# A change to a kernel

A Trainium2 kernel in raw Bass. Each change is traced through the code before it is run; then its result is given, and at the end why.

## The inputs

From the reference program:

~~~python
kernel_name = 'mk_gps_d2_gnn_r16_e1eab3'
~~~

The reference program's inputs, by name, type and shape:

~~~text
x: float32 [3125, 256]
src: int32 [50000]
dst: int32 [50000]
edge_weight: float32 [50000]
L0_gnn_W1: float32 [256, 256]
L0_gnn_b1: float32 [256]
L0_gnn_W2: float32 [256, 256]
L0_gnn_b2: float32 [256]
L0_mix_w_qkv: float32 [768, 256, 5]
L0_mix_bn_gamma: float32 [768]
L0_mix_bn_beta: float32 [768]
L0_mix_w_dw: float32 [768, 1, 5]
L0_mix_w_pw: float32 [768, 32, 1]
L0_mix_w_res: float32 [256, 512, 1]
L0_mix_b_res: float32 [256]
L0_ffn_Wr: float32 [256, 8]
L0_ffn_br: float32 [8]
L0_ffn_W1: float32 [8, 256, 512]
L0_ffn_b1: float32 [8, 512]
L0_ffn_W2: float32 [8, 512, 256]
L0_ffn_b2: float32 [8, 256]
L0_ffn_gamma: float32 [256]
L0_ffn_beta: float32 [256]
L1_gnn_W1: float32 [256, 1024]
L1_gnn_b1: float32 [1024]
L1_gnn_W2: float32 [1024, 256]
L1_gnn_b2: float32 [256]
L1_mix_kln_weight: float32 [8, 1, 32]
L1_mix_kln_bias: float32 [8, 1, 32]
L1_mix_vln_weight: float32 [8, 1, 32]
L1_mix_vln_bias: float32 [8, 1, 32]
L1_ffn_gate_w: float32 [256, 16]
L1_ffn_gate_b: float32 [16]
L1_ffn_w1: float32 [16, 256, 512]
L1_ffn_b1: float32 [16, 512]
L1_ffn_w2: float32 [16, 512, 256]
L1_ffn_b2: float32 [16, 256]
L1_ffn_gamma: float32 [256]
L1_ffn_beta: float32 [256]
~~~

## The kernel

This version passes the check below. Parts that the changes do not touch are left out, as marked.

~~~python
import math
from contextlib import ExitStack
import numpy as np
import concourse.bass as bass
from concourse import mybir
F32 = mybir.dt.float32
I32 = mybir.dt.int32
U32 = mybir.dt.uint32
BF16 = mybir.dt.bfloat16
ALU = mybir.AluOpType
ACT = mybir.ActivationFunctionType
AX = mybir.AxisListType
ds = bass.ds
P = 128
N = 3125
D = 256
KD = D // P
E = 50000
U = 5
T = -(-N // P)
NP = T * P
NI = T // U
TAIL = N - (T - 1) * P
assert T % U == 0
C = 4
GE = C * P
B = 4
G = -(-E // (GE * B)) * B
GB = G // B
W = 80
MAXR = -(-N // W)
NA = NP + P
BIG = 16384.0
LN = ("l0", "f0", "l1", "f1")
COPIES = ("l0", "f0", "f1")
COPIED = 2
CH = U * P
HALF = CH // 2
NCH = NP // CH
TD = 3 * D
KQ = TD // P
# ... lines 42 to 44 left out
TOPK = 2
TILES1 = (TOPK * N + E1 * (P - 1)) // P
PAIRS = -(-TILES1 // 2)
SLOTS = 2 * PAIRS * P
HC = 32
HEADS = D // HC
CAPACITY = float(math.ceil(N * 1.25 / E0))
MAXNORM = float(np.float32(1.0 - 1e-5))
ATANH_MAX = math.atanh(MAXNORM)
TINY = 1e-30
class Asked:
    def __init__(self, engine, asked, answered):
        self.engine, self.asked, self.answered, self.n = engine, asked, answered, 0
    def ask(self, instruction):
        self.n += 1
        instruction.then_inc(self.asked, 1)
        self.engine.wait_ge(self.answered, self.n)
    def take(self):
        self.n += 1
        self.engine.wait_ge(self.asked, self.n)
    def give(self, instruction):
        instruction.then_inc(self.answered, 1)
class Chain:
    def __init__(self, engine, semaphore):
        self.engine, self.semaphore = engine, semaphore
        self.before, self.n, self.base = 0, 0, None
    def __call__(self, instruction):
        instruction.then_inc(self.semaphore, 1)
        self.n += 1
        at = self.before + self.n
        self.engine.wait_ge(self.semaphore, at if self.base is None else self.base + at)
    def enter(self, i, per):
        self.before, self.n, self.per, self.base = self.before + self.n, 0, per, i * per
    def leave(self, times):
        assert self.n == self.per, (self.n, self.per)
        self.before, self.n, self.base = self.before + self.per * times, 0, None
def kernel_body(nc, A, out):
    with ExitStack() as ctx:
        def sb(name, shape, dt=F32):
            return ctx.enter_context(nc.sbuf_tensor(name, shape, dt))
        semaphores = {}
        def S(name):
            if name not in semaphores:
                semaphores[name] = ctx.enter_context(nc.semaphore(name))
            return semaphores[name]
        X = sb("X", [P, T, D])
        big = sb("big", [P, KD * NP + (KD + 1) * NA])
        XNT = big[:, 0:KD * NP].rearrange("p (k n) -> p k n", k=KD)
        ACC = big[:, KD * NP:KD * NP + (KD + 1) * NA].rearrange("p (k n) -> p k n", k=KD + 1)
        MB = sb("MB", [P, T, D])
        ident = sb("ident", [P, P])
        iota = sb("iota", [P, W])
        ones = sb("ones", [P, P])
# ... lines 98 to 100 left out
        before = sb("before", [P, P])
        pcol = sb("pcol", [P, 2])
        tables = sb("tables", [P, 4, (G + 1) * C])
        def table(k):
            return tables[:, k, :].rearrange("p (g c) -> p g c", c=C)
# ... lines 106 to 125 left out
        NWORK = 20640
        work = sb("work", [P, NWORK])
        PS = ctx.enter_context(nc.psum_tensor("PS", [P, 8, 512], F32))
        xn_dram = nc.dram_tensor("xn_table", (NP, D), F32).ap()
        xe_dram = nc.dram_tensor("expert_rows", (SLOTS + TOPK * P, D), F32).ap()
        xs_dram = nc.dram_tensor("xs_table", (NP, D), F32).ap()
        def areas(*sizes, start=0):
            at, found = start, []
            for n in sizes:
                found.append(work[:, at:at + n])
                at += n
            assert at <= NWORK, at
            return found
        def v3(ap, b):
            return ap.rearrange("p (a b) -> p a b", b=b)
# ... lines 141 to 144 left out
        GATHER = B * C * D + 3 * C * W
        xb = v3(gflat[:, 0:U * D], D)
        hb = v3(gflat[:, U * D:2 * U * D], D)
        mflat = MB[:, :, :].rearrange("p t d -> p (t d)")
# ... lines 149 to 166 left out
        Y = v3(areas(T * D, start=GATHER)[0], D)
# ... lines 168 to 170 left out
        f0w1_, f0w2_, f0h_, f0b1_, f0row_, gb0_, f0r_ = areas(
            TOPK * KD * F0, TOPK * 4 * D, TOPK * 4 * CH, TOPK * 4, 3 * D, 2 * D, 200, start=GATHER)
        f0w1 = f0w1_.rearrange("p (e k f) -> p e k f", e=TOPK, k=KD)
        f0w2 = f0w2_.rearrange("p (e k f) -> p e k f", e=TOPK, k=4)
# ... lines 175 to 179 left out
        wexp = f0r_[:, 122:124]
        g1w1_, g1w2_, g1h_, g1b1_, g1row_, kvp_, vwb_, kwc_, z_, = areas(
            KD * HID1, 8 * D, 8 * CH, 8, D, 4 * D, 2 * D, 8, 4 * D, start=GATHER)
# ... lines 183 to 185 left out
        kv = v3(kvp_[:, 0:D], P)
        kt1, kt2 = v3(kvp_[:, D:2 * D], P), v3(kvp_[:, 2 * D:3 * D], P)
        vwb, vbb = v3(vwb_[:, 0:D], P), v3(vwb_[:, D:2 * D], P)
        stg1 = gflat[:, 0:U * D].rearrange("p (u k n) -> p u k n", u=U, k=KD)
# ... lines 190 to 200 left out
        NTILE = 2 * PAIRS
# ... lines 202 to 220 left out
        def stage_end(eng, k):
            eng.drain().then_inc(S("stages"), 1)
            eng.wait_ge(S("stages"), 5 * k)
        def col(ap, t):
            return ap[:, ds(t, 1)]
        def tile_of(ap, t):
            return ap[:, ds(t, 1), :].rearrange("p a b -> p (a b)")
        def row(ap):
            return ap.rearrange("(a n) -> a n", a=1)
        full_groups, last_group = E // GE, E % GE
        def tiles_stats(src, i):
            nc.vector.sem_inc(S("dve_seen"), 1)
            for u in range(U):
                ins = nc.vector.bn_stats(tile_of(st, i * U + u), tile_of(src, i * U + u))
            return ins
        def ln_stats(v, ch, root, eps):
            for t in range(T):
                ins = nc.vector.bn_aggr(mv[:, t, :], st[:, t, :])
            ch(ins)
            root.ask(nc.vector.tensor_scalar(rs[:, :], mv[:, :, 1], eps, None, ALU.add))
            ch(nc.vector.reciprocal(rs[:, :], rs[:, :]))
            ch(nc.vector.scalar_tensor_tensor(out=nm[:, :], in0=mv[:, :, 0], scalar=-1.0, in1=rs[:, :],
                                              op0=ALU.mult, op1=ALU.mult))
        def root_of(fn, ap, scale=1.0):
            fn.take()
            fn.give(nc.scalar.activation(ap, ap, ACT.Sqrt, scale=scale))
        def ln_tiles_dve(v, s, scaled=None, extra=None):
            with v.Fori(0, NI) as i:
                for u in range(U):
                    t = i * U + u
                    v.wait_ge(S("ln_tp"), LN.index(s) * (T + U) + t + 1)
                    if s != "l1" and u < COPIED:
                        v.wait_ge(S("ln_mb"), COPIES.index(s) * (NI + 1) * COPIED + i * COPIED + u + 1)
                    nc.vector.tensor_scalar(xb[:, u, :], tile_of(X, t), col(rs, t), col(nm, t),
                                            ALU.mult, ALU.add).then_inc(S("ln_xb"), 1)
# ... lines 256 to 261 left out
        def ln_tiles_pe(pe, s, scaled=False, after=None):
            if s == "f0":
                nc.tensor.matmul(PS[:, 7, 0:KD], zeros[:, :], ident[:, 0:KD], start=True, stop=False, skip_group_check=True)
            nc.tensor.sem_inc(S("ln_tp"), U)
            with pe.Fori(0, NI) as i:
                for u in range(U):
                    t = i * U + u
                    pe.wait_ge(S("ln_xb"), LN.index(s) * T + t + 1)
                    pe.wait_ge(S("ln_free"), LN.index(s) * (T + U) + t + 1)
                    for k in range(KD):
                        ins = nc.tensor.transpose(PS[:, u, k * P:(k + 1) * P], xb[:, u, k * P:(k + 1) * P], ident[:, :])
                    if s == "f0":
                        for m in range(KD):
                            ins = nc.tensor.matmul(PS[:, 7, m:m + 1], xb[:, u, m * P:(m + 1) * P], ones[:, 0:1],
                                                   start=False, stop=False, skip_group_check=True)
                    if scaled:
                        pe.wait_ge(S(s + "_hb"), t + 1)
                        for k in range(KD):
                            ins = nc.tensor.transpose(PS[:, u, D + k * P:D + (k + 1) * P],
                                                      hb[:, u, k * P:(k + 1) * P], ident[:, :])
                        for m in range(KD):
                            nc.tensor.matmul(PS[:, 5 + m, 0:D], hb[:, u, m * P:(m + 1) * P], hb[:, u, :],
                                             start=False, stop=False, skip_group_check=True)
                            ins = nc.tensor.matmul(PS[:, 7, m:m + 1], hb[:, u, m * P:(m + 1) * P], ones[:, 0:1],
                                                   start=False, stop=False, skip_group_check=True)
                    ins.then_inc(S("ln_tp"), 1)
                if after is not None:
                    for u in range(U):
                        after(i, u, i * U + u)
        def ln_tiles_pool(pool, s):
            nc.gpsimd.sem_inc(S("ln_mb"), COPIED)
            with pool.Fori(0, NI) as i:
                for u in range(COPIED):
                    pool.wait_ge(S("ln_xb"), LN.index(s) * T + i * U + u + 1)
                    pool.sem_inc(S("idxs_seen"), 1)
                    nc.gpsimd.tensor_copy(tile_of(MB, i * U + u), xb[:, u, :]).then_inc(S("ln_mb"), 1)
        def ln_tiles_act(act, s, scaled=False):
            nc.scalar.sem_inc(S("ln_free"), U)
            act.wait_ge(S("norms"), ("l0", "f0", "l1", "f1").index(s) + 1)
            by, plus = (sc[:, 0, :], sc[:, 1, :]) if s == "l1" else (rs, nm)
            with act.Fori(0, NI) as i:
                for u in range(0 if s == "l1" else COPIED, U):
                    t = i * U + u
                    nc.scalar.activation(tile_of(MB, t), tile_of(X, t), ACT.Identity, bias=col(plus, t),
                                         scale=col(by, t)).then_inc(S("ln_mb_act"), 1)
                for u in range(U):
                    t = i * U + u
# ... lines 309 to 313 left out
        def table_store(sp, s, dram):
            with sp.Fori(0, NI) as i:
                if s == "l1":
                    sp.wait_ge(S("ln_mb_act"), 2 * NI * (U - COPIED) + i * U + U)
                else:
                    sp.wait_ge(S("ln_mb_act"), (i + 1) * (U - COPIED))
                    sp.wait_ge(S("ln_mb"), COPIES.index(s) * (NI + 1) * COPIED + i * COPIED + 2 * COPIED)
                sp.dma_start(dram.rearrange("(t p) d -> p t d", p=P)[:, ds(i * U, U), :],
                             MB[:, ds(i * U, U), :]).then_inc(S(s + "_table"), 16)
            sp.wait_ge(S(s + "_table"), 16 * NI)
        def gather_pool(pool, s, dram, r, b):
            for q in range(B):
                n = r * G + b * B + q
                nxt = (q + 1) % B
                pool.wait_ge(S(f"{s}_rows{nxt}"), (r * GB + b + (q + 1) // B) * (16 * C))
                nc.gpsimd.tensor_copy(idxs[:, nxt, :], tile_of(idx, b * B + q + 1)).then_inc(S(s + "_idxs"), 1)
                pool.wait_ge(S(s + "_sum"), n + 1)
                pool.wait_ge(S(s + "_idxs"), n + r + 1)
                nc.gpsimd.sem_inc(S("idxs_seen"), 1)
                for j in range(C):
                    nc.gpsimd.indirect_dma_start(
                        out=gath[:, q, j, :], out_offset=None, in_=dram,
                        in_offset=bass.IndirectOffsetOnAxis(ap=idxs[:, q, j:j + 1], axis=0),
                    ).then_inc(S(f"{s}_rows{q}"), 16)
        def first_indices(pool, s, r):
            if not isinstance(r, int):
                pool.wait_ge(S(s + "_idxs"), r * (G + 1))
                pool.sem_inc(S("idxs_seen"), 1)
            nc.gpsimd.tensor_copy(idxs[:, 0, :], tile_of(idx, 0)).then_inc(S(s + "_idxs"), 1)
        def gather_pe(pe, s, r, b, q, degrees):
            n = r * G + b * B + q
            h = q % 2
            pe.wait_ge(S(s + "_oh"), r * (G + 1) + b * B + q + 1)
            pe.wait_ge(S(f"{s}_rows{q}"), (r * GB + b + 1) * (16 * C))
            pe.wait_ge(S(s + "_added"), n + 1)
            for k in range(KD):
                for j in range(C):
                    ins = nc.tensor.matmul(PS[:, 5 + h, k * W:(k + 1) * W], gath[:, q, j, k * P:(k + 1) * P],
                                           oh[:, h, j, :], start=j == 0, stop=j == C - 1)
            if degrees:
                for j in range(C):
                    ins = nc.tensor.matmul(PS[:, 5 + h, KD * W:(KD + 1) * W], ones16[:, :], oh16[:, h, j, :],
                                           start=j == 0, stop=j == C - 1)
            ins.then_inc(S(s + "_sum"), 1)
        def windows(s, g, h, weighted):
            for j in range(C):
                at = rel[:, ds(g, 1), j:j + 1].rearrange("p a c -> p (a c)")
                wt_j = ewt[:, ds(g, 1), j:j + 1].rearrange("p a c -> p (a c)")
                if weighted:
                    nc.vector.tensor_scalar(oh16[:, h, j, :], iota[:, :], at, None, ALU.is_equal)
                    ins = nc.vector.tensor_scalar(oh[:, h, j, :], iota[:, :], at, wt_j, ALU.is_equal, ALU.mult)
                else:
                    ins = nc.vector.tensor_scalar(oh[:, h, j, :], iota[:, :], at, None, ALU.is_equal)
            ins.then_inc(S(s + "_oh"), 1)
        def gather_dve(v, s, r, b, q, weighted, step=None):
            g = b * B + q
            planes = KD + 1 if weighted else KD
            windows(s, g + 1, (q + 1) % 2, weighted)
            if step:
                step(b, q)
            v.wait_ge(S(s + "_sum"), r * G + g + 1 + B)
            start = v.value_load(base[0:1, ds(g, 1)], min_val=0, max_val=N)
            into = ACC[:, 0:planes, ds(start, W)]
            nc.vector.tensor_tensor(into, into, v3(PS[:, 5 + q % 2, 0:planes * W], W), ALU.add)\
                .then_inc(S(s + "_added"), 1)
            v.wait_ge(S(s + "_added"), r * G + g + 1 + 2)
        def next_round(v, s, r):
            nc.vector.tensor_scalar(rel[:, 0:G, :], rel[:, 0:G, :], -float(W), None, ALU.add)\
                .then_inc(S(s + "_round"), 1)
            nc.vector.tensor_scalar(base[:, :], base[:, :], float(W), float(N), ALU.add, ALU.min)\
                .then_inc(S(s + "_round"), 1)
            v.wait_ge(S(s + "_round"), r * 2 + 2)
        def gather_pool_all(pool, s, dram):
            first_indices(pool, s, 0)
            with pool.Fori(0, GB) as b:
                gather_pool(pool, s, dram, 0, b)
            more = pool.value_load(rounds[0:1, 0:1], min_val=1, max_val=MAXR)
            with pool.If(more > 1):
                with pool.Fori(1, more) as r:
                    first_indices(pool, s, r)
                    with pool.Fori(0, GB) as b:
                        gather_pool(pool, s, dram, r, b)
        def gather_pe_all(pe, s, degrees, step):
            nc.tensor.sem_inc(S(s + "_sum"), B)
            with pe.Fori(0, GB) as b:
                for q in range(B):
                    gather_pe(pe, s, 0, b, q, degrees)
                    step(b, q)
            more = pe.value_load(rounds[0:1, 0:1], min_val=1, max_val=MAXR)
            with pe.If(more > 1):
                with pe.Fori(1, more) as r:
                    with pe.Fori(0, GB) as b:
                        for q in range(B):
                            gather_pe(pe, s, r, b, q, degrees)
        def gather_dve_all(v, s, weighted, step):
            nc.vector.sem_inc(S(s + "_added"), 2)
            windows(s, 0, 0, weighted)
            with v.Fori(0, GB) as b:
                for q in range(B):
                    gather_dve(v, s, 0, b, q, weighted, step)
            next_round(v, s, 0)
            more = v.value_load(rounds[0:1, 0:1], min_val=1, max_val=MAXR)
            with v.If(more > 1):
                with v.Fori(1, more) as r:
                    windows(s, 0, 0, weighted)
                    with v.Fori(0, GB) as b:
                        for q in range(B):
                            gather_dve(v, s, r, b, q, weighted)
                    next_round(v, s, r)
        def slot(u):
            return PS[:, u % 4, 0:D]
        def slot_free(t, u):
            return t + 1 + {0: 4, 4: 1}.get(u, 0)
        def bank(u):
            return PS[:, u, 0:D]
        def up_pe(pe, s, c, weights, rhs, at0, units):
            for m, w in enumerate(weights):
                for h in range(2):
                    n = m * 2 + h
                    pe.wait_ge(S(s + "_upfree"), at0 + n + 1)
                    for k in range(KD):
                        ins = nc.tensor.matmul(PS[:, 4 + n % 4, 0:HALF], w[k], rhs(k, c * CH + h * HALF),
                                               start=k == 0, stop=k == KD - 1)
                    ins.then_inc(S(s + "_up"), 1)
        def up_act(act, s, c, units, at0, func, bias, into):
            for m in range(units // 2):
                for h in range(2):
                    n = m * 2 + h
                    act.wait_ge(S(s + "_up"), at0 + n + 1)
                    nc.scalar.activation(into(m)[:, h * HALF:(h + 1) * HALF], PS[:, 4 + n % 4, 0:HALF], func,
                                         bias=bias(m)).then_inc(S(s + "_upfree"), 1)
        def root_act(act, base, i):
            act.wait_ge(S("ln_var"), base + i + 1)
            nc.scalar.activation(rs5[:, :], rs5[:, :], ACT.Sqrt).then_inc(S("ln_root"), 1)
        def epilogue_act(act, base, i):
            root_act(act, base, i)
            act.wait_ge(S("ln_scale"), base + i + 1)
            act.sem_inc(S("act_seen"), 1)
            for u in range(U):
                ins = nc.scalar.activation(tile_of(MB, i * U + u), tile_of(MB, i * U + u), ACT.Identity,
                                           bias=nm5[:, u:u + 1], scale=rs5[:, u:u + 1])
            ins.then_inc(S("mbn"), 1)
        def epilogue_dve(v, ch, base, i, gb, last):
            v.sem_inc(S("dve_seen"), 1)
            for u in range(U):
                ins = nc.vector.bn_stats(st5[:, u, :], tile_of(MB, i * U + u))
            ch(ins)
            v.sem_inc(S("dve_seen"), 1)
            for u in range(U):
                ins = nc.vector.bn_aggr(mv5[:, u, :], st5[:, u, :])
            ch(ins)
            nc.vector.tensor_scalar(rs5[:, :], mv5[:, :, 1], 1e-5, None, ALU.add).then_inc(S("ln_var"), 1)
            v.wait_ge(S("ln_root"), base + i + 1)
            ch(nc.vector.reciprocal(rs5[:, :], rs5[:, :]))
            nc.vector.scalar_tensor_tensor(out=nm5[:, :], in0=mv5[:, :, 0], scalar=-1.0, in1=rs5[:, :],
                                           op0=ALU.mult, op1=ALU.mult).then_inc(S("ln_scale"), 1)
            v.wait_ge(S("mbn"), base + i + 1)
            mb = MB[:, ds(i * U, U), :]
            xx = X[:, ds(i * U, U), :]
            ch(nc.vector.tensor_tensor(mb, mb, gb[:, 0:1, :].to_broadcast((P, U, D)), ALU.mult))
            if last:
                ch(nc.vector.tensor_tensor(mb, mb, gb[:, 1:2, :].to_broadcast((P, U, D)), ALU.add))
            ch(nc.vector.tensor_tensor(xx, xx, mb, ALU.add))
            if last:
                v.sem_inc(S("x_final"), 1)
            else:
                ch(tiles_stats(X, i))
        EPILOGUE = 6
        @block.sync
        def _(sp):
            def load(dst, src, name):
                sp.dma_start(dst, src).then_inc(S(name), 16)
# ... lines 486 to 524 left out
            for h in range(KD):
                sp.dma_start(xe_dram.rearrange("(t p) d -> p t d", p=P)[:, :, h * P:(h + 1) * P],
                             zeros[:, :].rearrange("p (t d) -> p t d", t=1)
                             .to_broadcast((P, SLOTS // P + TOPK, P))).then_inc(S("slots_zero"), 16)
            stage_end(sp, 5)
            table_store(sp, "l1", xs_dram)
            stage_end(sp, 6)
            load(g1w1, A["g1_w1"].rearrange("(k p) o -> p k o", p=P), "w_g1")
            load(g1w2, A["g1_w2"].rearrange("(k p) o -> p k o", p=P), "w_g1")
            load(g1b1_, A["g1_b1"], "w_g1")
            load(g1row_[0:1, :], row(A["g1_b2"]), "w_g1")
            load(kwc_[:, 0:2], A["m1_kw"], "w_m1")
            load(kwc_[:, 2:4], A["m1_kb"], "w_m1")
            load(vwb_[:, 0:D], A["m1_vw"].partition_broadcast(P), "w_m1")
            load(vwb_[:, D:2 * D], A["m1_vb"].partition_broadcast(P), "w_m1")
            stage_end(sp, 7)
            stage_end(sp, 8)
            load(gate, A["f1_wg"].rearrange("(k p) e -> p k e", p=P), "w_gate")
            load(grow_[0:1, :], row(A["f1_bg"]), "w_gate")
            load(b2f[0:E1, :], A["f1_b2"], "w_gate")
            f1_w1, f1_w2 = (A[k].rearrange("e (k p) f -> p e k f", p=P) for k in ("f1_w1", "f1_w2"))
# ... lines 546 to 559 left out
            with sp.Fori(0, NI - 1) as i:
                sp.wait_ge(S("x_final"), i + 1)
                sp.dma_start(out[0:(T - U) * P, :].rearrange("(t p) d -> p t d", p=P)[:, ds(i * U, U), :],
                             X[:, ds(i * U, U), :]).then_inc(S("out"), 16)
            sp.wait_ge(S("x_final"), NI)
            sp.dma_start(out[(T - U) * P:(T - 1) * P, :].rearrange("(t p) d -> p t d", p=P),
                         X[:, T - U:T - 1, :]).then_inc(S("out"), 16)
            sp.dma_start(out[(T - 1) * P:N, :], X[0:TAIL, T - 1, :]).then_inc(S("out"), 16)
            sp.wait_ge(S("out"), 16 * (NI + 1))
        @block.gpsimd
        def _(pool):
# ... lines 571 to 586 left out
            pool.wait_ge(S("consts"), 6)
            nc.gpsimd.memset(ones[:, :], 1.0).then_inc(S("consts"), 1)
            nc.gpsimd.memset(zeros[:, :], 0.0).then_inc(S("consts"), 1)
            nc.gpsimd.memset(ones16[:, :], 1.0).then_inc(S("consts"), 1)
# ... lines 591 to 600 left out
            nc.gpsimd.memset(idx[:, G, :], 0).then_inc(S("consts"), 1)
            nc.gpsimd.memset(ACC[:, :, :], 0.0).then_inc(S("consts"), 1)
            nc.gpsimd.memset(H0T[:, :, NP:NP + P], 0.0).then_inc(S("consts"), 1)
            stage_end(pool, 1)
            ln_tiles_pool(pool, "l0")
            stage_end(pool, 2)
            gather_pool_all(pool, "g0", xn_dram)
            stage_end(pool, 3)
            stage_end(pool, 4)
            ln_tiles_pool(pool, "f0")
            nc.gpsimd.memset(ACC[:, 0:KD, :], 0.0)
            pool.wait_ge(S("w_f0n"), 32)
            pool.wait_ge(S("ln_mb_act"), 2 * NI * (U - COPIED))
            pool.wait_ge(S("ln_xb"), 2 * T)
            with pool.Fori(0, NI) as i:
                xx = X[:, ds(i * U, U), :]
                nc.gpsimd.tensor_tensor(xx, xx, gb0[:, 1:2, :].to_broadcast((P, U, D)), ALU.add)\
                    .then_inc(S("x_beta"), 1)
            stage_end(pool, 5)
            stage_end(pool, 6)
            gather_pool_all(pool, "g1", xs_dram)
            stage_end(pool, 7)
            stage_end(pool, 8)
            ln_tiles_pool(pool, "f1")
            stage_end(pool, 9)
            pool.wait_ge(S("f1_slots"), 1)
            pool.wait_ge(S("slots_zero"), 16 * KD)
            for t in range(T):
                if t >= U:
                    pool.wait_ge(S(f"f1_rows{t % U}"), t // U * 16 * TOPK)
                for k in range(TOPK):
                    nc.gpsimd.indirect_dma_start(
                        out=xe_dram, out_offset=bass.IndirectOffsetOnAxis(ap=slots[:, k, t:t + 1], axis=0),
                        in_=MB[:, t, :], in_offset=None).then_inc(S(f"f1_rows{t % U}"), 16)
            for u in range(U):
                pool.wait_ge(S(f"f1_rows{u}"), NI * 16 * TOPK)
            nc.gpsimd.sem_inc(S("f1_scattered"), 1)
            nc.gpsimd.sem_inc(S("f1_ys_free"), 2)
# ... lines 639 to 663 left out
        def _(act):
# ... lines 665 to 676 left out
            def mixer_relu(t):
                act.wait_ge(S("mix_conv"), t + 1)
                act.wait_ge(S("mix_hh"), t + 1)
                for j in range(KQ):
                    nc.scalar.activation(hh[:, 2 + j, :], PS[:, j // 4, (j % 4) * P:(j % 4 + 1) * P], ACT.Relu,
                                         bias=bnt[:, j:j + 1], scale=bns[:, j:j + 1]).then_inc(S("mix_h"), 1)
                act.wait_ge(S("mix_h"), t * KQ + KQ)
                nc.scalar.activation(hsq, hh[:, 2:8, :], ACT.Square)
# ... lines 685 to 739 left out
            def f0_up(c):
                act.wait_ge(S("f0_dn"), c * U + U)
                for e in range(TOPK):
                    up_act(act, "f0", c, 8, c * 16 + 8 * e, ACT.Gelu,
                           lambda m: f0b1_[:, 4 * e + m:4 * e + m + 1], lambda m: f0h[:, e, m, :])
# ... lines 745 to 754 left out
            for c in range(-(-T // 4)):
                act.wait_ge(S("dinv_mm"), c + 1)
                n = min(4 * P, NP - c * 4 * P)
                nc.scalar.activation(ACC[:, KD, c * 4 * P:c * 4 * P + n], PS[:, 3 + c % 2, 0:n], ACT.Copy)\
                    .then_inc(S("dinv_row"), 1)
            with act.Fori(0, T) as t:
                act.wait_ge(S("m1_c"), t + 1)
# ... lines 762 to 766 left out
            nc.scalar.sem_inc(S("g1_upfree"), 4)
            act.wait_ge(S("w_g1"), 16 * 4)
            with act.Fori(0, NCH) as c:
                act.wait_ge(S("g1_dn"), c * U + U)
# ... lines 771 to 778 left out
            def copy_xt(n, k):
                act.wait_ge(S("f1_tx"), n + 1 + 2)
                nc.scalar.activation(xt[:, k, :, :], v3(PS[:, k, 0:D], P), ACT.Copy).then_inc(S("f1_xt"), 1)
# ... lines 782 to 797 left out
        def _(pe):
# ... lines 799 to 837 left out
            def mixer_conv(t):
                for j in range(KQ):
                    for k in range(KD):
                        ins = nc.tensor.matmul(PS[:, j // 4, (j % 4) * P:(j % 4 + 1) * P],
                                               wc[:, k, j * P:(j + 1) * P], H0T[:, k, ds(t * P, P)],
                                               start=k == 0, stop=k == KD - 1)
                ins.then_inc(S("mix_conv"), 1)
            def mixer_pe(t, q):
# ... lines 846 to 864 left out
                elif q == 3:
# ... lines 866 to 871 left out
                    pe.wait_ge(S("mix_osq"), t + 1)
                    for j in range(4):
                        ins = nc.tensor.matmul(PS[:, 7, 0:1], osq[:, j, :], ones[:, 0:1], start=j == 0, stop=j == 3)
                    ins.then_inc(S("mix_ft"), 1)
            mixer_conv(0)
            nc.tensor.sem_inc(S("mix_ft"), 1)
            gather_pe_all(pe, "g0", True, mixer_pe)
            stage_end(pe, 3)
            nc.tensor.sem_inc(S("n0_mm"), U)
            pe.wait_ge(S("w_g0"), 16 * 4)
            pe.wait_ge(S("n0_brow"), 1)
            with pe.Fori(0, NI) as i:
                for u in range(U):
                    t = i * U + u
# ... lines 886 to 896 left out
            nc.tensor.matmul(PS[:, 7, 0:KD], zeros[:, :], ident[:, 0:KD], start=False, stop=True,
                             skip_group_check=True).then_inc(S("route_mm"), 1)
            pe.wait_ge(S("f0_ysum"), 1)
            pe.wait_ge(S("w_router"), 32)
            for k in range(KD):
                ins = nc.tensor.matmul(PS[0:1, 5, 0:E0], ysum[:, k:k + 1], wr[:, k, :], start=k == 0, stop=k == KD - 1)
            ins.then_inc(S("route_mm"), 1)
            pe.wait_ge(S("routed"), 1)
            nc.tensor.matmul(PS[:, 3, 0:TOPK], ones[0:1, :], r0[0:1, 8, 0:TOPK], start=True, stop=True)\
                .then_inc(S("route_mm"), 1)
            nc.tensor.sem_inc(S("f0_dn"), U)
            pe.wait_ge(S("w_f0"), 16 * 8)
            with pe.Fori(0, NCH) as c:
                for e in range(TOPK):
                    up_pe(pe, "f0", c, [[f0w1[:, e, k, m * P:(m + 1) * P] for k in range(KD)] for m in range(4)],
                          lambda k, at: XNT[:, k, ds(at, HALF)], c * 16 + 8 * e, 8)
                pe.wait_ge(S("f0_upfree"), c * 16 + 16 + 4)
                pe.wait_ge(S("f0_w2s"), 1)
                for u in range(U):
                    pe.wait_ge(S("f0_dfree"), slot_free(c * U + u, u))
                    nc.tensor.matmul(slot(u), ones[0:1, :], f0row_[0:1, 2 * D:3 * D], start=True, stop=False)
                    for e in range(TOPK):
                        for k in range(4):
                            ins = nc.tensor.matmul(slot(u), f0h[:, e, k, u * P:(u + 1) * P], f0w2[:, e, k, :],
                                                   start=False, stop=(e, k) == (TOPK - 1, 3))
                    ins.then_inc(S("f0_dn"), 1)
            stage_end(pe, 5)
            ln_tiles_pe(pe, "l1")
            stage_end(pe, 6)
            for at in range(0, D, P):
                nc.tensor.matmul(PS[:, 0, at:at + P], zeros[:, :], ident[:, :], start=at == 0, stop=False, skip_group_check=True)
                nc.tensor.matmul(PS[:, 1, at:at + P], zeros[:, :], ident[:, :], start=at == 0, stop=False, skip_group_check=True)
            nc.tensor.matmul(PS[:, 2, 0:KD], zeros[:, :], ident[:, 0:KD], start=True, stop=False, skip_group_check=True)
            nc.tensor.sem_inc(S("m1_mm"), 1)
            pe.wait_ge(S("dinv_diag"), 1)
            for c in range(-(-T // 4)):
                if c >= 2:
                    pe.wait_ge(S("dinv_row"), c - 1)
                n = min(4 * P, NP - c * 4 * P)
                nc.tensor.matmul(PS[:, 3 + c % 2, 0:n], ones[:, :], mflat[:, c * 4 * P:c * 4 * P + n],
                                 start=True, stop=True).then_inc(S("dinv_mm"), 1)
            def mixer1_pe(t, q):
                if q == 3:
                    pe.wait_ge(S("m1_z"), t + 1)
                    for m in range(KD):
                        nc.tensor.matmul(PS[:, 0, m * P:(m + 1) * P], zb[:, m * P:(m + 1) * P], zb[:, m * P:(m + 1) * P],
                                         start=False, stop=False, skip_group_check=True)
                        nc.tensor.matmul(PS[:, 2, m:m + 1], zb[:, m * P:(m + 1) * P], ones[:, 0:1],
                                         start=False, stop=False, skip_group_check=True)
                    nc.tensor.matmul(PS[:, 1, 0:D], ones[:, :], zb[:, 0:D],
                                     start=False, stop=False, skip_group_check=True).then_inc(S("m1_mm"), 1)
            gather_pe_all(pe, "g1", False, mixer1_pe)
            for b in range(2):
                nc.tensor.matmul(PS[:, b, 0:P], zeros[:, :], ident[:, :], start=False, stop=True, skip_group_check=True)
            nc.tensor.matmul(PS[:, 2, 0:KD], zeros[:, :], ident[:, 0:KD], start=False, stop=True, skip_group_check=True)
            stage_end(pe, 7)
            nc.tensor.sem_inc(S("g1_dn"), U)
            pe.wait_ge(S("w_g1"), 16 * 4)
            pe.wait_ge(S("agg"), 1)
            with pe.Fori(0, NCH) as c:
                up_pe(pe, "g1", c, [[g1w1[:, k, m * P:(m + 1) * P] for k in range(KD)] for m in range(8)],
                      lambda k, at: ACC[:, k, ds(at, HALF)], c * 16, 16)
                pe.wait_ge(S("g1_upfree"), c * 16 + 16 + 4)
                for u in range(U):
                    pe.wait_ge(S("g1_dfree"), slot_free(c * U + u, u))
                    pe.wait_ge(S("g1_stg"), c * U + u + 1)
                    nc.tensor.matmul(slot(u), ones[0:1, :], g1row_[0:1, :], start=True, stop=False)
                    for m in range(KD):
                        nc.tensor.matmul(slot(u)[:, m * P:(m + 1) * P], stg1[:, u, m, :], kv[:, m, :], start=False, stop=False)
                    for k in range(8):
                        ins = nc.tensor.matmul(slot(u), g1h[:, k, u * P:(u + 1) * P], g1w2[:, k, :],
                                               start=False, stop=k == 7)
                    ins.then_inc(S("g1_dn"), 1)
            stage_end(pe, 8)
            nc.tensor.sem_inc(S("f1_gate"), U)
            pe.wait_ge(S("w_gate"), 48)
            def gate_pe(i, u, t):
                pe.wait_ge(S("f1_stg"), t + 1)
                ins = nc.tensor.matmul(PS[:, u, D:D + E1], ones[0:1, :], grow_[0:1, :], start=True, stop=False)
                for k in range(KD):
                    ins = nc.tensor.matmul(PS[:, u, D:D + E1], stg2[:, u, k, :], gate[:, k, :],
                                           start=False, stop=k == KD - 1)
                ins.then_inc(S("f1_gate"), 1)
            ln_tiles_pe(pe, "f1", after=gate_pe)
            pe.wait_ge(S("f1_cnt"), 1)
            nc.tensor.matmul(PS[:, 5, 0:T * E1], before[:, :], cnt_, start=True, stop=True)
            nc.tensor.matmul(PS[:, 6, 0:T * E1], ones[:, :], cnt_, start=True, stop=True).then_inc(S("f1_rank"), 1)
            stage_end(pe, 9)
            pe.wait_ge(S("w_f1"), 64)
            pe.wait_ge(S("f1_b3"), 1)
            def transpose_x(n, k):
                pe.wait_ge(S(f"f1_xs{k}"), 16 + (n - k) * 8)
                for m in range(KD):
                    ins = nc.tensor.transpose(PS[:, k, m * P:(m + 1) * P], xs[:, k, m * P:(m + 1) * P], ident[:, :])
                ins.then_inc(S("f1_tx"), 1)
# ... lines 992 to 1021 left out
        def _(v):
# ... lines 1023 to 1164 left out
            ln_tiles_dve(v, "f0")
            v.wait_ge(S("route_mm"), 1)
            nc.vector.tensor_scalar(ysum, PS[:, 7, 0:KD], 1.0 / N, None, ALU.mult).then_inc(S("f0_ysum"), 1)
            v.wait_ge(S("route_mm"), 2)
            v.wait_ge(S("w_router"), 32)
            R = lambda k, n=E0: r0[0:1, k, 0:n]
# ... lines 1171 to 1186 left out
            ch(nc.vector.reciprocal(r0[0:1, 8, 0:1], R(6, 1)))
            ch(nc.vector.tensor_tensor(r0[0:1, 8, 1:2], r0[0:1, 8, 0:1], R(2, 1), ALU.mult))
            v.sem_inc(S("routed"), 1)
            v.wait_ge(S("route_mm"), 3)
            ch(nc.vector.tensor_copy(wexp, PS[:, 3, 0:TOPK]))
            v.wait_ge(S("w_f0"), 16 * 8)
            for e in range(TOPK):
                ch(nc.vector.tensor_scalar(f0w2[:, e, :, :], f0w2[:, e, :, :], wexp[:, e:e + 1], None, ALU.mult))
            ch(nc.vector.tensor_scalar(f0row_[0:1, 2 * D:3 * D], f0row_[0:1, 0:D], wexp[0:1, 0:1], None, ALU.mult))
            ch(nc.vector.scalar_tensor_tensor(out=f0row_[0:1, 2 * D:3 * D], in0=f0row_[0:1, D:2 * D],
                                              scalar=wexp[0:1, 1:2], in1=f0row_[0:1, 2 * D:3 * D],
                                              op0=ALU.mult, op1=ALU.add))
            v.sem_inc(S("f0_w2s"), 1)
            v.wait_ge(S("ln_mb"), 2 * (NI + 1) * COPIED)
            diag = v3(gflat[:, 0:NP], P)
            eye = ident[:, :].rearrange("p (a n) -> p a n", a=1).to_broadcast((P, T, P))
            ch(nc.vector.tensor_tensor(diag, v3(ACC[:, KD, 0:NP], P), eye, ALU.mult))
            ch(nc.vector.tensor_reduce(out=dinvc[:, :], in_=diag, axis=AX.X, op=ALU.add))
            nc.vector.sem_inc(S("f0_dfree"), U)
            v.wait_ge(S("w_f0n"), 32)
            v.wait_ge(S("x_beta"), NI)
            with v.Fori(0, NCH) as c:
                for u in range(U):
                    t = c * U + u
                    v.wait_ge(S("f0_dn"), t + 1 + U)
                    nc.vector.tensor_tensor(tile_of(MB, t), tile_of(MB, t), slot(u), ALU.add)\
                        .then_inc(S("f0_dfree"), 1)
                v.wait_ge(S("f0_dfree"), c * U + 2 * U)
                ch.enter(c, EPILOGUE)
                epilogue_dve(v, ch, 0, c, gb0, False)
            ch.leave(NCH)
            stage_end(v, 5)
            nc.vector.tensor_scalar(rel[:, 0:G, :], rel0[:, :, :], 0.0, None, ALU.add)
            nc.vector.tensor_copy(base[:, :], base0[:, :])
            dinv, some = dinvc[:, :], sc[:, 2, :]
            ch(nc.vector.tensor_scalar(some, dinv, 0.0, None, ALU.is_gt))
# ... lines 1223 to 1232 left out
            def mixer1_dve(t, q):
# ... lines 1234 to 1246 left out
                elif q == 2:
# ... lines 1248 to 1254 left out
                    v.wait_ge(S("m1_r"), t * 3 + 3)
                    inv = hst[:, 3, :].rearrange("p (h a) -> p h a", a=1).to_broadcast((P, HEADS, HC))
                    nc.vector.tensor_tensor(z8, z8, inv, ALU.mult).then_inc(S("m1_z"), 1)
            spread = v3(mflat[:, 0:NP], P)
            nc.vector.tensor_tensor(spread, eye, dinvc[:, :].rearrange("p (t a) -> p t a", a=1)
                                    .to_broadcast((P, T, P)), ALU.mult).then_inc(S("dinv_diag"), 1)
            gather_dve_all(v, "g1", False, mixer1_dve)
            stage_end(v, 7)
            v.wait_ge(S("w_m1"), 64)
            for m in range(KD):
                zcol = sc[:, 2, m:m + 1]
                ch(nc.vector.tensor_copy(zcol, PS[:, 2, m:m + 1]))
                ch(nc.vector.tensor_tensor(kt1[:, m, :], vwb[:, m, :], PS[:, 0, m * P:(m + 1) * P], ALU.mult))
                ch(nc.vector.scalar_tensor_tensor(out=kt1[:, m, :], in0=vbb[:, m, :], scalar=zcol, in1=kt1[:, m, :],
                                                  op0=ALU.mult, op1=ALU.add))
                ch(nc.vector.tensor_scalar(kt1[:, m, :], kt1[:, m, :], kwc_[:, m:m + 1], None, ALU.mult))
                ch(nc.vector.tensor_tensor(kt2[:, m, :], vwb[:, m, :], PS[:, 1, m * P:(m + 1) * P], ALU.mult))
                ch(nc.vector.scalar_tensor_tensor(out=kt2[:, m, :], in0=vbb[:, m, :], scalar=float(N), in1=kt2[:, m, :],
                                                  op0=ALU.mult, op1=ALU.add))
                ch(nc.vector.scalar_tensor_tensor(out=kv[:, m, :], in0=kt2[:, m, :], scalar=kwc_[:, 2 + m:3 + m],
                                                  in1=kt1[:, m, :], op0=ALU.mult, op1=ALU.add))
                ch(nc.vector.scalar_tensor_tensor(out=kv[:, m, :], in0=kv[:, m, :], scalar=1.0 / N, in1=blockones[:, :],
                                                  op0=ALU.mult, op1=ALU.mult))
                ch(nc.vector.tensor_tensor(kv[:, m, :], kv[:, m, :], ident[:, :], ALU.add))
            for k in range(KD):
                ch(nc.vector.tensor_tensor(ACC[:, k, 0:NP], ACC[:, k, 0:NP], ACC[:, KD, 0:NP], ALU.mult))
            v.sem_inc(S("agg"), 1)
            nc.vector.sem_inc(S("g1_dfree"), U)
            with v.Fori(0, NCH) as c:
                for u in range(U):
                    t = c * U + u
                    v.wait_ge(S("g1_dn"), t + 1)
                    nc.vector.tensor_copy(stg1[:, u, :, :], XNT[:, :, ds(t * P, P)]).then_inc(S("g1_stg"), 1)
                for u in range(U):
                    t = c * U + u
# ... lines 1290 to 1299 left out
            def gate_dve(i):
                for u in range(U):
                    t = i * U + u
                    v.wait_ge(S("ln_free"), 3 * (T + U) + t + 1 + U)
                    v.wait_ge(S("f1_gate"), t + 1)
                    nc.vector.tensor_copy(stg2[:, u, :, :], XNT[:, :, ds(t * P, P)]).then_inc(S("f1_stg"), 1)
                for u in range(U):
                    t = i * U + u
                    v.wait_ge(S("f1_gate"), t + 1 + U)
                    nc.vector.tensor_copy(tile_of(lg, t), PS[:, u, D:D + E1]).then_inc(S("f1_lg"), 1)
# ... lines 1310 to 1324 left out
            def by_node(ap):
                return ap.rearrange("p (t a) -> p t a", a=1).to_broadcast((P, T, E1))
            def by_expert(ap, n=T):
                return ap.rearrange("p (a e) -> p a e", a=1).to_broadcast((P, n, E1))
# ... lines 1329 to 1380 left out
            def expert_weights(n, k):
                e = v.value_load(eji[0:1, ds(n, 1)], min_val=0, max_val=E1 - 1)
                nc.vector.tensor_copy(b1s[:, k, :], tile_of(b1t, e))
                nc.vector.tensor_copy(w1s_[:, k * KD * F1:(k + 1) * KD * F1],
                                      e_w1[:, ds(e, 1), :, :].rearrange("p a k f -> p (a k f)")).then_inc(S("f1_w"), 1)
            def pick_bias(n, k):
                nc.vector.tensor_scalar(sel[0:96, k, :], ej_[0:96, ds(n, 1)].to_broadcast((96, P)),
                                        pcol[0:96, 1:2], None, ALU.is_equal).then_inc(S("f1_sel"), 1)
# ... lines 1389 to 1407 left out
            with v.Fori(0, NI) as i:
                for k in range(TOPK):
                    for u in range(U):
                        t = i * U + u
                        if k == 0:
                            v.wait_ge(S(f"f1_rows{u}"), (NI + i + 1) * 16 * TOPK)
                        ins = nc.vector.scalar_tensor_tensor(out=tile_of(MB, t), in0=cmb[:, u, k, :],
                                                             scalar=col((p1, p2)[k], t), in1=tile_of(MB, t),
                                                             op0=ALU.mult, op1=ALU.add)
                        ins.then_inc(S("f1_cmb" if k else "f1_cmb0"), 1)
                    if k == 0:
                        v.wait_ge(S("f1_cmb0"), i * U + U)
# ... lines 1420 to 1423 left out
def kernel(**inputs):
# ... lines 1425 to 1429 left out
    def by_partition(v):
        return np.swapaxes(v.reshape(*v.shape[:-1], -1, P), -1, -2)
# ... lines 1432 to 1448 left out
    dram = {k: nc.dram_tensor(f"in_{k}", v.shape, mybir.dt.from_np(v.dtype), kind="ExternalInput").ap()
            for k, v in laid.items()}
    out = nc.dram_tensor("out_x", (N, D), F32, kind="ExternalOutput").ap()
# ... lines 1452 to 1455 left out
~~~

## The check

Each version is built for the chip and then run in the instruction-level simulator with its race detector on. The run must end, and the outputs must be finite and agree with the reference within bounds. A version can fail by a data race, a semaphore race, a deadlock, NaN or inf, wrong values, a read of memory that it has not written, or a refusal by the build. The simulator fills memory that was never written with NaN and refuses most reads of bytes that still belong to an earlier tile. The race detector takes semaphore waits and drains, with what follows from them, as order. Queue order serves between TensorE's matmuls and transposes, except in the row-tile case below; on another engine it does not order a compute instruction's write after an earlier compute instruction's read, whatever the distance. It also counts as data races, when nothing orders them, two engines on one PSUM bank and 32-partition quadrant, reads included; two matmuls from different row tiles of one tiling mode into one bank and quadrant; and two Pool instructions in which different Q7 cores both read or both write the same 16 partitions, the cores being counted from each operand's start partition. A wait on an engine's compute instruction covers its earlier compute instructions. Most reads of SBUF or PSUM bytes last written under another tensor's name are refused, padding included.

## Change 1, to the kernel above

~~~diff
--- before.py
+++ after.py
@@ -394,7 +394,6 @@
                     with pool.Fori(0, GB) as b:
                         gather_pool(pool, s, dram, r, b)
         def gather_pe_all(pe, s, degrees, step):
-            nc.tensor.sem_inc(S(s + "_sum"), B)
             with pe.Fori(0, GB) as b:
                 for q in range(B):
                     gather_pe(pe, s, 0, b, q, degrees)
@@ -532,7 +531,7 @@
             load(g1w1, A["g1_w1"].rearrange("(k p) o -> p k o", p=P), "w_g1")
             load(g1w2, A["g1_w2"].rearrange("(k p) o -> p k o", p=P), "w_g1")
             load(g1b1_, A["g1_b1"], "w_g1")
-            load(g1row_[0:1, :], row(A["g1_b2"]), "w_g1")
+            load(g1row_, A["g1_b2"].partition_broadcast(P), "w_g1")
             load(kwc_[:, 0:2], A["m1_kw"], "w_m1")
             load(kwc_[:, 2:4], A["m1_kb"], "w_m1")
             load(vwb_[:, 0:D], A["m1_vw"].partition_broadcast(P), "w_m1")
@@ -609,8 +608,14 @@
             stage_end(pool, 4)
             ln_tiles_pool(pool, "f0")
             nc.gpsimd.memset(ACC[:, 0:KD, :], 0.0)
+            pool.wait_ge(S("f0_brow"), 2)
+            pool.wait_ge(S("ln_mb_act"), 2 * NI * (U - COPIED))
+            pool.wait_ge(S("ln_mb"), 2 * (NI + 1) * COPIED)
+            with pool.Fori(0, NI) as i:
+                mb = MB[:, ds(i * U, U), :]
+                nc.gpsimd.tensor_tensor(mb, mb, f0row_[:, 0:D].rearrange("p (a d) -> p a d", a=1)
+                                        .to_broadcast((P, U, D)), ALU.add).then_inc(S("x_beta"), 1)
             pool.wait_ge(S("w_f0n"), 32)
-            pool.wait_ge(S("ln_mb_act"), 2 * NI * (U - COPIED))
             pool.wait_ge(S("ln_xb"), 2 * T)
             with pool.Fori(0, NI) as i:
                 xx = X[:, ds(i * U, U), :]
@@ -620,6 +625,11 @@
             stage_end(pool, 6)
             gather_pool_all(pool, "g1", xs_dram)
             stage_end(pool, 7)
+            pool.wait_ge(S("w_g1"), 16 * 4)
+            with pool.Fori(0, NI) as i:
+                xx = X[:, ds(i * U, U), :]
+                nc.gpsimd.tensor_tensor(xx, xx, g1row_.rearrange("p (a d) -> p a d", a=1).to_broadcast((P, U, D)), ALU.add)\
+                    .then_inc(S("x_beta"), 1)
             stage_end(pool, 8)
             ln_tiles_pool(pool, "f1")
             stage_end(pool, 9)
@@ -875,6 +885,7 @@
                     ins.then_inc(S("mix_ft"), 1)
             mixer_conv(0)
             nc.tensor.sem_inc(S("mix_ft"), 1)
+            nc.tensor.sem_inc(S("g0_sum"), B)
             gather_pe_all(pe, "g0", True, mixer_pe)
             stage_end(pe, 3)
             nc.tensor.sem_inc(S("n0_mm"), U)
@@ -906,6 +917,9 @@
                 .then_inc(S("route_mm"), 1)
             nc.tensor.sem_inc(S("f0_dn"), U)
             pe.wait_ge(S("w_f0"), 16 * 8)
+            pe.wait_ge(S("f0_brow"), 1)
+            nc.tensor.matmul(PS[:, 2, 0:D], ones[0:1, :], f0row_[0:1, 2 * D:3 * D], start=True, stop=True)\
+                .then_inc(S("route_mm"), 1)
             with pe.Fori(0, NCH) as c:
                 for e in range(TOPK):
                     up_pe(pe, "f0", c, [[f0w1[:, e, k, m * P:(m + 1) * P] for k in range(KD)] for m in range(4)],
@@ -914,11 +928,10 @@
                 pe.wait_ge(S("f0_w2s"), 1)
                 for u in range(U):
                     pe.wait_ge(S("f0_dfree"), slot_free(c * U + u, u))
-                    nc.tensor.matmul(slot(u), ones[0:1, :], f0row_[0:1, 2 * D:3 * D], start=True, stop=False)
                     for e in range(TOPK):
                         for k in range(4):
                             ins = nc.tensor.matmul(slot(u), f0h[:, e, k, u * P:(u + 1) * P], f0w2[:, e, k, :],
-                                                   start=False, stop=(e, k) == (TOPK - 1, 3))
+                                                   start=(e, k) == (0, 0), stop=(e, k) == (TOPK - 1, 3))
                     ins.then_inc(S("f0_dn"), 1)
             stage_end(pe, 5)
             ln_tiles_pe(pe, "l1")
@@ -928,13 +941,6 @@
                 nc.tensor.matmul(PS[:, 1, at:at + P], zeros[:, :], ident[:, :], start=at == 0, stop=False, skip_group_check=True)
             nc.tensor.matmul(PS[:, 2, 0:KD], zeros[:, :], ident[:, 0:KD], start=True, stop=False, skip_group_check=True)
             nc.tensor.sem_inc(S("m1_mm"), 1)
-            pe.wait_ge(S("dinv_diag"), 1)
-            for c in range(-(-T // 4)):
-                if c >= 2:
-                    pe.wait_ge(S("dinv_row"), c - 1)
-                n = min(4 * P, NP - c * 4 * P)
-                nc.tensor.matmul(PS[:, 3 + c % 2, 0:n], ones[:, :], mflat[:, c * 4 * P:c * 4 * P + n],
-                                 start=True, stop=True).then_inc(S("dinv_mm"), 1)
             def mixer1_pe(t, q):
                 if q == 3:
                     pe.wait_ge(S("m1_z"), t + 1)
@@ -945,6 +951,14 @@
                                          start=False, stop=False, skip_group_check=True)
                     nc.tensor.matmul(PS[:, 1, 0:D], ones[:, :], zb[:, 0:D],
                                      start=False, stop=False, skip_group_check=True).then_inc(S("m1_mm"), 1)
+            nc.tensor.sem_inc(S("g1_sum"), B)
+            pe.wait_ge(S("dinv_diag"), 1)
+            for c in range(-(-T // 4)):
+                if c >= 2:
+                    pe.wait_ge(S("dinv_row"), c - 1)
+                n = min(4 * P, NP - c * 4 * P)
+                nc.tensor.matmul(PS[:, 3 + c % 2, 0:n], ones[:, :], mflat[:, c * 4 * P:c * 4 * P + n],
+                                 start=True, stop=True).then_inc(S("dinv_mm"), 1)
             gather_pe_all(pe, "g1", False, mixer1_pe)
             for b in range(2):
                 nc.tensor.matmul(PS[:, b, 0:P], zeros[:, :], ident[:, :], start=False, stop=True, skip_group_check=True)
@@ -952,20 +966,21 @@
             stage_end(pe, 7)
             nc.tensor.sem_inc(S("g1_dn"), U)
             pe.wait_ge(S("w_g1"), 16 * 4)
-            pe.wait_ge(S("agg"), 1)
             with pe.Fori(0, NCH) as c:
+                pe.wait_ge(S("agg"), c + 1)
                 up_pe(pe, "g1", c, [[g1w1[:, k, m * P:(m + 1) * P] for k in range(KD)] for m in range(8)],
                       lambda k, at: ACC[:, k, ds(at, HALF)], c * 16, 16)
                 pe.wait_ge(S("g1_upfree"), c * 16 + 16 + 4)
+                pe.wait_ge(S("kv"), 1)
                 for u in range(U):
                     pe.wait_ge(S("g1_dfree"), slot_free(c * U + u, u))
                     pe.wait_ge(S("g1_stg"), c * U + u + 1)
-                    nc.tensor.matmul(slot(u), ones[0:1, :], g1row_[0:1, :], start=True, stop=False)
-                    for m in range(KD):
-                        nc.tensor.matmul(slot(u)[:, m * P:(m + 1) * P], stg1[:, u, m, :], kv[:, m, :], start=False, stop=False)
                     for k in range(8):
                         ins = nc.tensor.matmul(slot(u), g1h[:, k, u * P:(u + 1) * P], g1w2[:, k, :],
-                                               start=False, stop=k == 7)
+                                               start=k == 0, stop=k == 7)
+                        for m in range(KD if k == 0 else 0):
+                            nc.tensor.matmul(slot(u)[:, m * P:(m + 1) * P], stg1[:, u, m, :], kv[:, m, :],
+                                             start=False, stop=False)
                     ins.then_inc(S("g1_dn"), 1)
             stage_end(pe, 8)
             nc.tensor.sem_inc(S("f1_gate"), U)
@@ -1190,13 +1205,16 @@
             v.wait_ge(S("route_mm"), 3)
             ch(nc.vector.tensor_copy(wexp, PS[:, 3, 0:TOPK]))
             v.wait_ge(S("w_f0"), 16 * 8)
+            ch(nc.vector.tensor_scalar(f0row_[0:1, 2 * D:3 * D], f0row_[0:1, 0:D], wexp[0:1, 0:1], None, ALU.mult))
+            nc.vector.scalar_tensor_tensor(out=f0row_[0:1, 2 * D:3 * D], in0=f0row_[0:1, D:2 * D],
+                                           scalar=wexp[0:1, 1:2], in1=f0row_[0:1, 2 * D:3 * D],
+                                           op0=ALU.mult, op1=ALU.add).then_inc(S("f0_brow"), 1)
             for e in range(TOPK):
-                ch(nc.vector.tensor_scalar(f0w2[:, e, :, :], f0w2[:, e, :, :], wexp[:, e:e + 1], None, ALU.mult))
-            ch(nc.vector.tensor_scalar(f0row_[0:1, 2 * D:3 * D], f0row_[0:1, 0:D], wexp[0:1, 0:1], None, ALU.mult))
-            ch(nc.vector.scalar_tensor_tensor(out=f0row_[0:1, 2 * D:3 * D], in0=f0row_[0:1, D:2 * D],
-                                              scalar=wexp[0:1, 1:2], in1=f0row_[0:1, 2 * D:3 * D],
-                                              op0=ALU.mult, op1=ALU.add))
+                ins = nc.vector.tensor_scalar(f0w2[:, e, :, :], f0w2[:, e, :, :], wexp[:, e:e + 1], None, ALU.mult)
+            ch(ins)
             v.sem_inc(S("f0_w2s"), 1)
+            v.wait_ge(S("route_mm"), 4)
+            nc.vector.tensor_copy(f0row_[:, 0:D], PS[:, 2, 0:D]).then_inc(S("f0_brow"), 1)
             v.wait_ge(S("ln_mb"), 2 * (NI + 1) * COPIED)
             diag = v3(gflat[:, 0:NP], P)
             eye = ident[:, :].rearrange("p (a n) -> p a n", a=1).to_broadcast((P, T, P))
@@ -1213,6 +1231,7 @@
                         .then_inc(S("f0_dfree"), 1)
                 v.wait_ge(S("f0_dfree"), c * U + 2 * U)
                 ch.enter(c, EPILOGUE)
+                v.wait_ge(S("x_beta"), NI + c + 1)
                 epilogue_dve(v, ch, 0, c, gb0, False)
             ch.leave(NCH)
             stage_end(v, 5)
@@ -1260,6 +1279,10 @@
                                     .to_broadcast((P, T, P)), ALU.mult).then_inc(S("dinv_diag"), 1)
             gather_dve_all(v, "g1", False, mixer1_dve)
             stage_end(v, 7)
+            for c in range(NCH):
+                acc = ACC[:, 0:KD, c * CH:(c + 1) * CH]
+                nc.vector.tensor_tensor(acc, acc, ACC[:, KD:KD + 1, c * CH:(c + 1) * CH].to_broadcast((P, KD, CH)),
+                                        ALU.mult).then_inc(S("agg"), 1)
             v.wait_ge(S("w_m1"), 64)
             for m in range(KD):
                 zcol = sc[:, 2, m:m + 1]
@@ -1276,10 +1299,9 @@
                 ch(nc.vector.scalar_tensor_tensor(out=kv[:, m, :], in0=kv[:, m, :], scalar=1.0 / N, in1=blockones[:, :],
                                                   op0=ALU.mult, op1=ALU.mult))
                 ch(nc.vector.tensor_tensor(kv[:, m, :], kv[:, m, :], ident[:, :], ALU.add))
-            for k in range(KD):
-                ch(nc.vector.tensor_tensor(ACC[:, k, 0:NP], ACC[:, k, 0:NP], ACC[:, KD, 0:NP], ALU.mult))
-            v.sem_inc(S("agg"), 1)
+            v.sem_inc(S("kv"), 1)
             nc.vector.sem_inc(S("g1_dfree"), U)
+            v.wait_ge(S("x_beta"), 3 * NI)
             with v.Fori(0, NCH) as c:
                 for u in range(U):
                     t = c * U + u
~~~

### Trace

**1. Hunks in order.**
- `gather_pe_all` loses the `_sum` increment by B. It returns before both calls, on `g0_sum` and, above the dinv loop, on `g1_sum`.
- `g1row_` is loaded by broadcast on all partitions.
- Pool, stage 5: a new loop adds `f0row_[:, 0:D]` to MB, giving NI increments of `x_beta`. The `ln_mb_act` wait moves up.
- Pool, after stage 7: X += `g1row_`, giving NI more.
- PE: a new matmul into bank 2 makes `route_mm` 4. The f0 bias matmul per tile goes, and `start` moves to (0,0).
- PE: the dinv loop moves below the definition of `mixer1_pe`.
- PE, g1: `agg` is waited per chunk, `kv` is new, the bias matmul goes, and the kv matmuls follow k=0.
- DVE: the bias row is computed first with `f0_brow`, then bank 2 is copied to `f0row_[:, 0:D]`. New waits on `x_beta`; the ACC scaling is by chunk and comes before kv.

**2. Early `sum` increments.** T = 25, NI = 5, B = 4. For g1 Pool waits `g1_sum >= n+1`, so groups 0..3 may now be gathered while PE does dinv. Could that overwrite something live? Pool has passed `stage_end(pool, 6)`, which waits for all five engines' drains. The dinv matmuls read `mflat` and `ones` and write banks 3 and 4, while gathers write `gath`. Group matmuls still add one each, so DVE's `r * G + g + 1 + B` keeps its meaning. For g0 the increment moves to just before the call. Closed.

**3. The f0 bias handshake.** DVE: `ch(tensor_scalar ...)` writes 2D:3D of row 0, then `scalar_tensor_tensor` increments `f0_brow` to 1. PE waits `w_f0` and `f0_brow` 1, issues the bank 2 matmul, and `route_mm` becomes 4. DVE scales f0w2, increments `f0_w2s`, waits for 4, copies bank 2, and `f0_brow` becomes 2. Pool waits for 2. Is there a cycle? PE needs nothing that Pool does after its new `f0_brow` wait before this matmul, and DVE's wait for 4 is on PE. PE's later `f0_dfree` waits need DVE's U, which follows the copy and the wait on `ln_mb`, raised by `ln_tiles_pool` before Pool's new wait. No cycle.

**4. Bank 2 conflicts.** Before: f0's transpose for t = 22 wrote bank 2, read out by a left-out consumer. PE's loop waits on `ln_free` only reach consumer count t = 19, so what orders the last read of bank 2? ACT's deciding lines in `ln_tiles_act` are left out, as are routing lines 1171 to 1186. The unchanged `PS[:, 3, 0:TOPK]` matmul needs t = 23's reader finished, and t = 22's reader precedes it on that engine if one engine does them all; `f0_brow` lies after `routed` as well. Nothing printed contradicts this. After: PE next writes bank 2 at u=2, c=0, waiting `f0_dfree >= 3`. DVE's `sem_inc` of U comes after `ch` waits on `diag` and the reduce, and these cover the copy. Up matmuls use banks 4..7. No printed conflict.

**5. `f0row_` bytes.** The copy overwrites 0:D. Its earlier reader, the `tensor_scalar` from `f0row_[0:1, 0:D]`, has its own `ch` wait, so the write after read is ordered. PE reads 2D:3D only. Rows 1..127 are first written by the copy and first read by Pool after `f0_brow` 2. The two f0w2 scalings touch disjoint e, and `ch(ins)` covers both before `f0_w2s`.

**6. Pool's MB loop.** `ln_mb_act` target: 2·5·3 = 30. `ln_mb` target: 2·6·2 = 24, which is 12 from l0 and 12 from f0. So both writers of MB are complete. DVE's first MB add follows `x_beta >= 5`, and the first five increments can only be the MB loop, being earlier on the same queue. Then X's loop: `x_beta >= 5+c+1`, at c=0 6, c=2 8, c=4 10, exactly before the epilogue uses X chunk c. Pool writing chunk c+1 meanwhile is disjoint. The X loop keeps its `w_f0n` and `ln_xb` waits. Both inputs are SBUF, legal for Pool.

The value: formerly slot = bias + products, added to MB before the statistics; now the bias enters MB first. Same sum. PSUM accumulation starts at (0,0) over the full slot, so no stale bank contents enter. `ch.enter` is followed by a bare wait, so EPILOGUE = 6 still matches.

**7. `g1row_`.** The broadcast load fills P × D after stage 6. Its columns belong to one slice of the `areas` list that also holds `z_`, so rows 1..127 do not meet the mixer's buffers. `w_g1` still counts four loads, 64. Pool waits 64 and is past stage 7, then adds to X; `x_beta` reaches 15. DVE waits `3 * NI` before its g1 loop, hence before it touches X there. Does X receive slot directly, so that adding the bias to X is the same value? Lines 1290 to 1299 are left out. The kv matrix has `ident` added, and `stg1` is XNT, which fits a residual sum into X; the verdict does not rest on a guess against it. The loads for f1 come after stage 8, whose drain covers Pool's reads.

**8. `agg` by chunk.** DVE multiplies `ACC[:, 0:KD, c*640:(c+1)*640]` by row KD broadcast over KD; five increments. The product is the former one and covers NP = 3200. PE at c waits c+1 and reads columns c·640 with halves of 320; at c=4 it ends at 3200. DVE writing chunk c+1 is disjoint. Row KD was filled by ACT before stage 7.

The old `agg` also kept PE behind the kv computation. Now up matmuls run beside DVE's reads of banks 0..2, but they write banks 4..7. The writes to banks 0..3 still follow `pe.wait_ge(S("kv"), 1)`, which comes after the last `ch`, and `g1_dfree`. `up_act` writes g1h, apart from the kv buffers. No race.

**9. g1 group order.** For each u: k=0 with `start=True` over all 256 columns, kv's two half-column matmuls accumulate, then k=1..7, stop at 7. By the Trainium skill's page on PSUM, the first matmul clears the bank's bits and sets those of its columns, so the halves add rather than overwrite. `ins` remains the k=7 matmul, which carries `g1_dn`. `g1_stg` precedes all. Could DVE be stuck at `3 * NI` while Pool waits for it? Pool's third loop needs only `w_g1`. DVE then proceeds to stg1, whose `g1_dn >= t+1` is met by the initial U.

**10. Weighing.** No fault follows from the printed lines. The riskiest new access is the bank 2 bias matmul and its copy; its later reuse is closed by `nc.vector.sem_inc(S("f0_dfree"), U)` behind the `ch` waits, and its earlier reader by the routing order that bank 3 also needs. The residual doubt is the left-out g1 tail. The forecast is that the version passes.

Verdict before the run: it passes the check (chance of passing: 87 in 100).

### Result

The version passed the check.

## Why change 1 passed

A near version failed with a data race:

~~~text
RaceCondition: Single-core race (core 0)
READ(MB) without proper synchronization with prior op WRITE(MB) which is Pool instruction #551, but this READ is only synchronized with Pool instructions through #550.
Prior Instruction I-660 :  PL TensorCopy out=[dt.float32@MB_set:R[Pool_tmp_665][[6400, 128], [1, 256]]] in=[dt.float32@work_set:[[20640, 128], [1, 256]]]  update:S[ln_mb]++1
Current Instruction I-690 :  PL TensorTensor out=[dt.float32@MB_set:R[Pool_tmp_697][[6400, 128], [1, 1280]]] in=[dt.float32@MB_set:R[Pool_tmp_697][[6400, 128], [1, 1280]], dt.float32@work_set+14280:[[20640, 128], [0, 5], [1, 256]]] op=AluOpType.add  update:S[x_beta]++1
~~~

From that version to this one:

~~~diff
--- before.py
+++ after.py
@@ -611,4 +611,5 @@
             pool.wait_ge(S("f0_brow"), 2)
             pool.wait_ge(S("ln_mb_act"), 2 * NI * (U - COPIED))
+            pool.wait_ge(S("ln_mb"), 2 * (NI + 1) * COPIED)
             with pool.Fori(0, NI) as i:
                 mb = MB[:, ds(i * U, U), :]
~~~

The place most easily broken is Pool's new loop, which reads and rewrites MB as `[P, U, D]` right after `ln_tiles_pool(pool, "f0")` wrote MB tiles on the same engine with `tensor_copy(...).then_inc(S("ln_mb"), 1)`. Queue order on Pool does not order that read after that write in the check, which accepts only waits or drains. The Trainium skill's GPSIMD page says consecutive Pool instructions are no barrier between Q7 cores, though the stale read it reports is of partitions a different core wrote, and here both instructions span the same 128 partitions.

The line that keeps it right is `pool.wait_ge(S("ln_mb"), 2 * (NI + 1) * COPIED)`. Its target is 2·6·2 = 24: each of l0 and f0 gives 2 by `sem_inc` and 10 by copies, so 24 needs the last f0 copy.

The near version lacks exactly this line. Its message names the pair: the TensorCopy I-660 writing MB with `S[ln_mb]++1`, and the TensorTensor I-690 reading MB with `S[x_beta]++1`, synchronized with Pool only through #550 while the write is #551. The other waits, on `f0_brow` and `ln_mb_act`, leave that copy uncovered: before `f0_brow`, DVE's own waits on `ln_mb` in `ln_tiles_dve` reach only 22, which does not include the two copies of the last iteration, and I-660, which reads `xb` at u = 0, is the first of those two. The rule comes from the message and the check; whether silicon would go wrong here is not run.

On a chip. No chip run of this version is shown, and a pass in the simulator leaves that open.

The trace in hindsight. The forecast was right. Step 6 decided it: the `ln_mb` target of 24, 12 from each of l0 and f0, recounts correctly. Step 4 holds at "u=2, c=0, waiting `f0_dfree >= 3`": `slot_free(2, 2)` is 3, and since `f0_w2s` is raised before DVE's copy of bank 2, the wait on `f0_dfree` is the one that guards that copy. Step 2's gloss on `stage_end(pool, 6)` holds: 5·6 drains. Steps 4 and 7 rested on left-out lines; the pass settles, for the simulator, the earlier reader of bank 2 and the g1 tail adding into X.

To carry over. When a Pool loop is added that reads a buffer an earlier Pool instruction wrote, check for a wait that covers that writer's last write, such as one on its own semaphore whose count includes its last increment, or for an explicit drain between them; Pool queue order is not enough.
